# A change to a kernel

A Trainium2 kernel in raw Bass. Each change is traced through the code before it is run; then its result is given, and at the end why.

## The inputs

The reference program's inputs, by name, type and shape:

~~~text
x: float32 [4096, 256]
adj: bool [4096, 4096]
L0_gnn_masked_x: float32 [4096, 256]
L0_gnn_Wlq: float32 [256, 256]
L0_gnn_Wlk: float32 [256, 256]
L0_gnn_Wlv: float32 [256, 256]
L0_gnn_blv: float32 [256]
L0_gnn_Wgq: float32 [256, 256]
L0_gnn_Wgk: float32 [256, 256]
L0_gnn_Wgv: float32 [256, 256]
L0_gnn_bgv: float32 [256]
L0_gnn_Wes: float32 [256, 1]
L0_gnn_Wev: float32 [256, 256]
L0_gnn_bev: float32 [256]
L0_ffn_ln_g: float32 [256]
L0_ffn_ln_b: float32 [256]
L0_ffn_attn_w: float32 [256, 256]
L0_ffn_attn_b: float32 [256]
L0_ffn_gate_w: float32 [8, 256]
L0_ffn_fc1_w: float32 [8, 1024, 256]
L0_ffn_fc1_b: float32 [8, 1024]
L0_ffn_fc2_w: float32 [8, 256, 1024]
L0_ffn_fc2_b: float32 [8, 256]
L0_ffn_next_w: float32 [256, 256]
L0_ffn_next_b: float32 [256]
~~~

## The kernel

This version passes the check below. Parts that the changes do not touch are left out, as marked.

~~~python
import concourse.bass as bass
from concourse import mybir
from contextlib import ExitStack
fp32 = mybir.dt.float32
fp32r = mybir.dt.float32r
uint8 = mybir.dt.uint8
ALU = mybir.AluOpType
ACT = mybir.ActivationFunctionType
AX = mybir.AxisListType
N, D, E, HID = 4096, 256, 8, 1024
P = 128
KD = D // P
# ... lines 13 to 21 left out
WLV, WEV, WATT, WNEXT = range(4)
BLOCKS = E
KT = NT
TILES = BLOCKS * KT
LEAD = 5
LAG = KT + LEAD
# ... lines 28 to 30 left out
VRING = 3
def wait(engine, semaphore, value):
    if isinstance(value, int) and value <= 0:
        return
    engine.wait_ge(semaphore, value)
# ... lines 36 to 42 left out
def gnn_moe_kernel(nc, x, mx, mxT, adj, wlqT, wlkT, wgkT, wgqT, wgv, bgv, wes, wlv, blv, wev, bev,
# ... lines 44 to 51 left out
    whi_dram = scratch("whi_scratch", (P, 4, KD, D))
    wlo_dram = scratch("wlo_scratch", (P, 4, KD, D))
    kt_dram = scratch("kt_scratch", (BLOCKS, P, TG, D))
    ctx = ExitStack()
    with ctx:
# ... lines 57 to 74 left out
        def sem(name):
            return ctx.enter_context(nc.semaphore(name))
        settled = {}
        def settle(engine):
            if engine.engine not in settled:
                settled[engine.engine] = sem(f"settled_{len(settled)}")
            engine.sem_inc(settled[engine.engine], 1)
# ... lines 82 to 111 left out
        v_in = rings("v_in", [P, VRING, 2, 2 * D], fp32r)
# ... lines 113 to 134 left out
        table_in = rings("table_in", [P, 1])
        st6 = rings("st6", [P, TG, 6])
        mv = rings("mv", [P, 2, TG, 2])
        veps = rings("veps", [P, TG])
        mhalf = rings("mhalf", [P, TG])
        rstd = rings("rstd", [P, 2, TG])
        nmr = rings("nmr", [P, 2, TG])
        lng = rings("lng", [P, KD])
        lnb = rings("lnb", [P, KD])
        xsum = rings("xsum", [P, KD, NG])
        xtotal = rings("xtotal", [P, KD])
        def under_slot(first, last):
            return region(slots_at + first * SLOT, slots_at + (last + 1) * SLOT)
        qw = under_slot(15, 15)("qw", [P, KD, D])
        w_all = under_slot(16, 19)("w_all", [P, 4, KD, D])
        w_low = under_slot(20, 23)("w_low", [P, 4, KD, D], fp32r)
        w_high = under_slot(24, 27)("w_high", [P, 4, KD, D], fp32r)
        xg = under_slot(28, 31)("xg", [P, 2, TG, D])
        lnf = under_slot(32, 33)("lnf", [P, TG, D])
        wgv_in = under_slot(34, 34)("wgv_in", [P, KD, D])
        wq_in = under_slot(35, 36)("wq_in", [P, 2, KD, D])
        second = region(q_at + 6 * SLOT, q_at + 8 * SLOT)
        qw_hi = second("qw_hi", [P, KD, D], fp32r)
        qw_lo = second("qw_lo", [P, KD, D], fp32r)
        tops = region(rings_at, q_at)
        wlv0_b = tops("wlv0_b", [P, D])
        blv_row = tops("blv_row", [1, D])
        xbar_c = tops("xbar_c", [P, KD, P])
        ones = tops("ones", [P, P])
        share = tops("share", [P, P])
        before = region(flow_at, uT_at + 4 * SLOT)
        mg_lo = before("mg_lo", [P, 2, KD, CH], fp32r)
        mg_raw = nc.alloc_sbuf_tensor_at("mg_raw", [P, 2, KD, CH], fp32, offset=flow_at)
        mg_hi = before("mg_hi", [P, 2, KD, CH], fp32r)
        vst = before("vst", [P, TG, 2 * D], fp32r)
        before("unused", [P, CH])
        q_out = before("q_out", [P, KD, CH])
        mx0 = before("mx0", [P, TG, D])
        x_in = [sem(f"x_in{i}") for i in range(2)]
        mg_in = [sem(f"mg_in{i}") for i in range(2)]
        wq_loaded, wg_loaded, w_loaded, rows_loaded, wlv_loaded = (
            sem(n) for n in ("wq_loaded", "wg_loaded", "w_loaded", "rows_loaded", "wlv_loaded"))
        ident_ready, consts_ready, ones_ready = sem("ident_ready"), sem("consts_ready"), sem("ones_ready")
        stats_done, mv_ready, veps_ready, rstd_ready, ln_ready = (
            sem(n) for n in ("stats_done", "mv_ready", "veps_ready", "rstd_ready", "ln_ready"))
        nmr_ready, vhi_ready, vlo_ready, v_stored, tr_done, thi_ready, tlo_ready = (
            sem(n) for n in ("nmr_ready", "vhi_ready", "vlo_ready", "v_stored", "tr_done", "thi_ready", "tlo_ready"))
        mhi_ready, mlo_ready, mlo_0_ready, q_done, q_copied, q_stored = (
            sem(n) for n in ("mhi_ready", "mlo_ready", "mlo_0_ready", "q_done", "q_copied", "q_stored"))
        qw_done, qw_ready, qwhi_ready, qwlo_ready, gw_done, gw_ready = (
            sem(n) for n in ("qw_done", "qw_ready", "qwhi_ready", "qwlo_ready", "gw_done", "gw_ready"))
        xtotal_ready, xbar_ready, xbar_added, xbar_fixed, rows_done, attc_done, attg_ready = (
            sem(n) for n in ("xtotal_ready", "xbar_ready", "xbar_added", "xbar_fixed", "rows_done",
                             "attc_done", "attg_ready"))
        wlv_ready, whi_ready, wlo_ready, w_stored, row_ready = (
            sem(n) for n in ("wlv_ready", "whi_ready", "wlo_ready", "w_stored", "row_ready"))
        q0hi_ready, attcol_ready, wes_loaded, mx0_loaded = (sem(n) for n in ("q0hi_ready", "attcol_ready", "wes_loaded", "mx0_loaded"))
        q_loaded = [sem(f"q_loaded{i}") for i in range(2)]
        adj_in = [sem(f"adj_in{i}") for i in range(2)]
        v_loaded = [sem(f"v_loaded{i}") for i in range(VRING)]
        mx_loaded, qhi_ready, qlo_ready = sem("mx_loaded"), sem("qhi_ready"), sem("qlo_ready")
        def load_queries(sp, n):
# ... lines 197 to 204 stand in the diff
            sp.dma_start(mxt[:, :], mx[row:row + P]).then_inc(mx_loaded, 16)
        s_ps = [ps(ctx, f"s_ps{i}") for i in range(3)]
        u_ps = [ps(ctx, f"u_ps{k}") for k in range(KD)]
        kept_ps = ps(ctx, "kept_ps")
        mb_ps = ps(ctx, "mb_ps")
        mt_ps = ps(ctx, "mt_ps")
        tr_ps, q_ps = u_ps, [mb_ps, mt_ps]
        qw_ps, gw_ps, attc_ps = s_ps
        score_done, bias_ready, masked, kept, centred = (
            sem(n) for n in ("score_done", "bias_ready", "masked", "kept", "centred"))
        phi_ready, pall_ready, plo_ready, pv_done = (sem(n) for n in ("phi_ready", "pall_ready", "plo_ready", "pv_done"))
        late_low_ready = sem("late_low_ready")
        turned, local_ready, top_ready, spread_ready, spread_done = (
            sem(n) for n in ("turned", "local_ready", "top_ready", "spread_ready", "spread_done"))
        extra_dotted, extra_topped, gap_ready, extra_exped = (
            sem(n) for n in ("extra_dotted", "extra_topped", "gap_ready", "extra_exped"))
        u0_copied, u1_copied, uhigh_ready, ulow_ready, u_stored = (
            sem(n) for n in ("u0_copied", "u1_copied", "uhigh_ready", "ulow_ready", "u_stored"))
        sum_done, gsum_ready, den_ready, rden_ready, coef_ready, coef_stored = (
            sem(n) for n in ("sum_done", "gsum_ready", "den_ready", "rden_ready", "coef_ready", "coef_stored"))
        STEPS = TILES + LAG
        def ends_block(t):
            x = t - LAG
            return x // KT - 1 if x >= KT and x % KT == 0 else None
        def sum_bank(n):
            return kept_ps if n == BLOCKS - 1 else mt_ps
        LAST = TILES - KT
        FREED = TILES - SLOTS + 3
        def is_late(y):
            return y >= LAST + 4 and y % 3 == 2
        def late_lows(y):
            return sum(is_late(i) for i in range(y))
        def freed(slot):
            return TILES - SLOTS + slot + 4
        def centred_in(t):
            y = t - LAG + AHEAD
            if y < LAST:
                return [y] if y >= 0 else []
            i = y - LAST
            return [z for z in range(LAST + 3 * i // 2, LAST + 3 * (i + 1) // 2) if z < TILES]
        HR = 4
        WLEFT = 3
        xt_ps, vp_ps, ap_ps = s_ps[2], s_ps[0], s_ps[1]
        h_ps, y_ps, zp_ps = [mb_ps, mt_ps], u_ps, kept_ps
        keys = region(lnT_at, slots_at)
        raw = keys("raw", [P, HB, 2 * D])
        e_hi = keys("e_hi", [P, HB, 2 * D], fp32r)
        e_lo = keys("e_lo", [P, HB, 2 * D], fp32r)
        w_hi = keys("w_hi", [P, 4, KD, D], fp32r)
        w_lo = keys("w_lo", [P, 4, KD, D], fp32r)
        early = region(rings_at, flow_at)
        x1_mid = early("x1_mid", [P, TG, D])
        uT_hi = early("uT_hi", [P, KD, CH], fp32r)
        uT_lo = early("uT_lo", [P, KD, CH], fp32r)
        mT = early("mT", [P, KD, CH])
        mT_hi = early("mT_hi", [P, KD, CH], fp32r)
        mx4 = early("mx4", [P, TG, D])
        x4 = early("x4", [P, TG, D])
        nextb_b = early("nextb_b", [P, D])
        oldest = region(slots_at + (SLOTS - 3) * SLOT, rings_at)
        comb = oldest("comb", [P, 2, D])
        res = oldest("res", [P, TG, D])
        spent = region(slots_at, slots_at + (SLOTS - 3) * SLOT)
        resm = spent("resm", [P, 2, D])
        x1_next = spent("x1_next", [P, TG, D])
        kt = spent("kt", [P, TG, D])
        mT_lo = spent("mT_lo", [P, KD, CH], fp32r)
        xf = spent("xf", [P, TG, D])
        xn = spent("xn", [P, TG, D])
        xa = spent("xa", [P, 2, CH])
        nT_hi = spent("nT_hi", [P, KD, RUN], fp32r)
        nT_lo = spent("nT_lo", [P, KD, RUN], fp32r)
        xT_hi = spent("xT_hi", [P, 2, KD, CH], fp32r)
        xT_lo = spent("xT_lo", [P, 2, KD, CH], fp32r)
        h_hi = spent("h_hi", [P, HR, CH], fp32r)
        h_lo = spent("h_lo", [P, HR, CH], fp32r)
        yf = spent("yf", [P, KD, CH])
        flow = region(flow_at, uT_at)
        hf = flow("hf", [P, HR, CH])
        y_hi = flow("y_hi", [P, KD, CH], fp32r)
        y_lo = flow("y_lo", [P, KD, CH], fp32r)
        zt = flow("zt", [P, 2, 2, D])
        zg = flow("zg", [P, 2, 2, D])
        results = region(uT_at, uT_at + 4 * SLOT)
        o4 = results("o4", [P, 2, 2, D])
        x1_here = results("x1_here", [P, TG, D])
        u_loaded, mt_loaded, x_loaded, b_loaded, w_back, rows_back = (
            sem(n) for n in ("u_loaded", "mt_loaded", "x_loaded", "b_loaded", "w_back", "rows_back"))
        w_late = sem("w_late")
        raw_in = [sem(f"raw_in{i}") for i in range(4)]
        out_stored = [sem(f"out_stored{i}") for i in range(2)]
        (ehi_ready, elo_ready, mthi_ready, mtlo_ready, ktg_ready, kt_ready, kt_stored, kt_loaded,
         proj_done, comb_ready, vp_taken, resm_ready, x1_ready) = (sem(n) for n in (
             "ehi_ready", "elo_ready", "mthi_ready", "mtlo_ready", "ktg_ready", "kt_ready", "kt_stored", "kt_loaded",
             "proj_done", "comb_ready", "vp_taken", "resm_ready", "x1_ready"))
        (half_ready, cst_done, cmv_ready, cve_ready, crstd_ready, xn_ready, xf_ready, nt_done, nthi_ready, ntlo_ready,
         att_done, xft_done, xaf_ready, xa_ready, xthi_ready, xtlo_ready) = (sem(n) for n in (
             "half_ready", "cst_done", "cmv_ready", "cve_ready", "crstd_ready", "xn_ready", "xf_ready", "nt_done",
             "nthi_ready", "ntlo_ready", "att_done", "xft_done", "xaf_ready", "xa_ready", "xthi_ready", "xtlo_ready"))
        (fc1_done, gelu_done, hhi_ready, hlo_ready, y_half_done, fc2_done, y_ready, yhi_ready, ylo_ready, z_done, zt_ready, zg_ready,
         o_ready, x1_saved, x1_moved) = (sem(n) for n in (
             "fc1_done", "gelu_done", "hhi_ready", "hlo_ready", "y_half_done", "fc2_done", "y_ready", "yhi_ready", "ylo_ready",
             "z_done", "zt_ready", "zg_ready", "o_ready", "x1_saved", "x1_moved"))
        def last_layer_bank(e, m):
            return h_ps[0] if e == E - 1 and m == 1 else zp_ps
        with nc.Block() as block:
            @block.sync
            def _(sp):
                def load_weights(e, i):
                    wait(sp, elo_ready, 8 * e - 6 + 2 * i)
                    sp.dma_start(raw[:, 2 * i:2 * i + 2], wffn[e, :, 2 * i:2 * i + 2]).then_inc(raw_in[i], 16)
                def load_results(n):
                    sp.dma_start(uT_hi[:, :, :].bitcast(fp32), uhi_dram[n]).then_inc(u_loaded, 16)
                    sp.dma_start(uT_lo[:, :, :].bitcast(fp32), ulo_dram[n]).then_inc(u_loaded, 16)
                    sp.dma_start(coef4[:, :, :], coef_dram[n]).then_inc(u_loaded, 16)
                    sp.dma_start(kt[:, :, :], kt_dram[n]).then_inc(kt_loaded, 16)
                def load_inputs(n):
                    load_turned(n)
                    load_rows(n)
                def load_turned(n):
                    for m in range(2):
                        row = m * (N // 2) + n * RUN
                        sp.dma_start(mT[:, :, m * RUN:(m + 1) * RUN], mxT[:, bass.ds(row, RUN)].rearrange("(k p) q -> p k q", p=P)).then_inc(mt_loaded, 16)
                def load_rows(n):
                    for m in range(2):
                        row = m * (N // 2) + n * RUN
                        tiles = slice(2 * m, 2 * m + 2)
                        sp.dma_start(mx4[:, tiles], mx[bass.ds(row, RUN)].rearrange("(t p) d -> p t d", p=P)).then_inc(x_loaded, 16)
                        sp.dma_start(x4[:, tiles], x[bass.ds(row, RUN)].rearrange("(t p) d -> p t d", p=P)).then_inc(x_loaded, 16)
                def load_tokens(n):
                    wait(sp, x1_ready, 2 * n)
                    load_results(n)
                    load_inputs(n)
                def store(e):
                    for m in range(2):
                        sp.wait_ge(o_ready, 2 * e + m + 1)
                        sp.dma_start(out[bass.ds(m * (N // 2) + e * RUN, RUN)].rearrange("(t p) d -> p t d", p=P),
                                     o4[:, m]).then_inc(out_stored[m], 16)
                def save(n):
                    sp.wait_ge(x1_ready, 2 * n + 2)
                    wait(sp, x1_moved, 16 * n)
                    sp.dma_start(x1_mid[:, :, :], x1_next[:, :, :]).then_inc(x1_saved, 16)
                def first_loads(t):
                    if t == TILES:
                        sp.wait_ge(score_done, TILES)
                        sp.wait_ge(masked, TILES)
                        sp.dma_start(uT_hi[:, :, :].bitcast(fp32), uhi_dram[0]).then_inc(u_loaded, 16)
                    if t == TILES + 1:
                        sp.dma_start(uT_lo[:, :, :].bitcast(fp32), ulo_dram[0]).then_inc(u_loaded, 16)
                        sp.dma_start(coef4[:, :, :], coef_dram[0]).then_inc(u_loaded, 16)
                    if t == TILES + 3:
                        load_turned(0)
                    if t == TILES + 6:
                        sp.wait_ge(pall_ready, freed(4))
                        sp.dma_start(kt[:, :, :], kt_dram[0]).then_inc(kt_loaded, 16)
                    if t == TILES + 5:
                        sp.dma_start(w_hi[:, WLV:WEV + 1].bitcast(fp32), whi_dram[:, WLV:WEV + 1]).then_inc(w_back, 16)
                    if t == TILES + 7:
                        sp.dma_start(w_lo[:, WLV:WEV + 1].bitcast(fp32), wlo_dram[:, WLV:WEV + 1]).then_inc(w_back, 16)
                    if t == TILES + 9:
                        load_rows(0)
                    if t == TILES + 13:
                        sp.dma_start(w_hi[:, WATT].bitcast(fp32), whi_dram[:, WATT]).then_inc(w_back, 16)
                        sp.dma_start(w_lo[:, WATT].bitcast(fp32), wlo_dram[:, WATT]).then_inc(w_back, 16)
                    if t in (TILES + 15, TILES + 17, TILES + 19, TILES + 21):
                        load_weights(0, (t - TILES - 15) // 2)
                    if t == TILES + 23:
                        sp.dma_start(w_hi[:, WNEXT].bitcast(fp32), whi_dram[:, WNEXT]).then_inc(w_late, 16)
                        sp.dma_start(w_lo[:, WNEXT].bitcast(fp32), wlo_dram[:, WNEXT]).then_inc(w_late, 16)
                        sp.dma_start(nextb_b[:, :], next_b.partition_broadcast(P)).then_inc(rows_back, 16)
                    if t == TILES + 25:
                        save(0)
                    if t == TILES + 27:
                        load_tokens(1)
                def load_x(g):
                    sp.dma_start(xg[:, g % 2], x[g * CH:(g + 1) * CH].rearrange("(t p) d -> p t d", p=P)).then_inc(x_in[g % 2], 16)
                def load_masked(g):
                    for m in range(2):
                        row = m * (N // 2) + g * RUN
                        sp.dma_start(mg_raw[:, g % 2, :, m * RUN:(m + 1) * RUN],
                                     mxT[:, row:row + RUN].rearrange("(k p) q -> p k q", p=P)).then_inc(mg_in[g % 2], 16)
                def group(g):
                    if g == 0:
                        sp.wait_ge(qw_done, 1)
                        for n, w in enumerate((wgkT, wgqT)):
                            sp.dma_start(wq_in[:, n], kblocks(w)).then_inc(wg_loaded, 16)
                        for n, w in enumerate((wlv, wev, attn_wT, next_wT)):
                            sp.dma_start(w_all[:, n], kblocks(w)).then_inc(w_loaded, 16)
                        sp.dma_start(wlv0_b[:, :], wlv[0].partition_broadcast(P)).then_inc(wlv_loaded, 16)
                        sp.dma_start(blv_row[:, :], blv[None, :]).then_inc(wlv_loaded, 16)
                    if g + 2 < NG:
                        sp.wait_ge(ln_ready, g + 1)
                        load_x(g + 2)
                    if g + 2 < NG:
                        sp.wait_ge(q_done, 2 * g + 2)
                        load_masked(g + 2)
                    if g == 3:
                        sp.wait_ge(wlo_ready, 4)
                        sp.dma_start(whi_dram, w_high[:, :, :, :].bitcast(fp32)).then_inc(w_stored, 16)
                        sp.dma_start(wlo_dram, w_low[:, :, :, :].bitcast(fp32)).then_inc(w_stored, 16)
                    if g == 4:
                        sp.dma_start(wes_b[:, :], wes.partition_broadcast(P)).then_inc(wes_loaded, 16)
                        for m in range(2):
                            sp.dma_start(mx0[:, 2 * m:2 * m + 2],
                                         mx[m * (N // 2):m * (N // 2) + RUN].rearrange("(t p) d -> p t d", p=P)).then_inc(mx0_loaded, 16)
                        sp.dma_start(wgv_in[:, :, :], kblocks(wgv)).then_inc(wg_loaded, 16)
                        for dst, row in ((gv_b, bgv), (bev_b, bev)):
                            sp.dma_start(dst[:, :], row.partition_broadcast(P)).then_inc(rows_loaded, 16)
                    sp.wait_ge(vlo_ready, g + 1)
                    sp.dma_start(v_dram[g * TG:(g + 1) * TG].rearrange("t p c -> p t c"), vst[:, :, :].bitcast(fp32)).then_inc(v_stored, 16)
                    if g > 0:
                        sp.wait_ge(q_copied, 2 * g)
                        sp.dma_start(q_dram[g], q_out[:, :, :]).then_inc(q_stored, 16)
                    if g + 1 > 1:
                        wait(sp, bias_ready, 4 * g)
                        load_adjacency(sp, g + 1)
                load_x(0)
                for n, w in enumerate((wlqT, wlkT)):
                    sp.dma_start(wq_in[:, n], kblocks(w)).then_inc(wq_loaded, 16)
                load_masked(0)
                load_x(1)
                load_masked(1)
                sp.dma_start(lng[:, :], ln_g).then_inc(rows_loaded, 16)
                sp.dma_start(lnb[:, :], ln_b).then_inc(rows_loaded, 16)
                sp.dma_start(attnb_c[:, :], attn_b).then_inc(rows_loaded, 16)
                load_adjacency(sp, 0)
                load_adjacency(sp, 1)
                for g in range(NG):
                    group(g)
                sp.wait_ge(q_stored, 16 * (NG - 1))
                load_queries(sp, 1)
                load_masked_rows(sp, 1, 0)
                sp.wait_ge(v_stored, 16 * NG)
                sp.wait_ge(q_done, 2 * NG)
                for i in range(VRING):
                    load_values(sp, i)
                sp.dma_start(b1_c[:, :], b1).then_inc(b_loaded, 16)
                sp.dma_start(b2_c[:, :], b2).then_inc(b_loaded, 16)
                for t in range(KT, STEPS + 8):
                    n, k = divmod(t, KT)
# ... lines 445 to 454 stand in the diff
                        load_queries(sp, n + 1)
                    if k in (7, 13, 19, 25) and n < BLOCKS:
                        m = 4 * n + (k - 7) // 6 + 1
                        if m < 4 * BLOCKS:
                            sp.wait_ge(extra_dotted, 2 * m)
                            load_masked_rows(sp, m // 4, m % 4)
                    ended = ends_block(t - 3)
                    if ended is not None:
                        sp.wait_ge(ulow_ready, 2 * ended + 2)
                        sp.dma_start(uhi_dram[ended], uT_high[:, :, :].bitcast(fp32)).then_inc(u_stored, 16)
                        sp.dma_start(ulo_dram[ended], uT_low[:, :, :].bitcast(fp32)).then_inc(u_stored, 16)
                    ended = ends_block(t - 6)
                    if ended is not None:
                        sp.wait_ge(coef_ready, 3 * ended + 3)
                        sp.dma_start(coef_dram[ended], coefs[:, 0:3]).then_inc(coef_stored, 16)
                    ended = ends_block(t - 20)
                    if ended is not None and ended < BLOCKS - 1:
                        sp.wait_ge(kt_ready, 4 * ended + 4)
                        sp.dma_start(kt_dram[ended], kt_out[:, :, :]).then_inc(kt_stored, 16)
                for i in range(4):
                    load_weights(1, i)
                for e in range(E + 1):
                    if e + 2 < E:
                        load_tokens(e + 2)
                    if e > 0:
                        store(e - 1)
                    if e < E:
                        sp.wait_ge(x1_saved, 16 * e + 16)
                        if e == 0:
                            sp.wait_ge(kt_ready, 4 * BLOCKS)
                            sp.dma_start(kt_dram[BLOCKS - 1], kt_out[:, :, :]).then_inc(kt_stored, 16)
                            sp.wait_ge(kt_stored, 16 * BLOCKS)
                            sp.wait_ge(u_stored, 32 * BLOCKS)
                        wait(sp, o_ready, 2 * e)
                        sp.dma_start(x1_here[:, :, :], x1_mid[:, :, :]).then_inc(x1_moved, 16)
                    if e + 1 < E:
                        save(e + 1)
                    if e + 2 < E:
                        for i in range(4):
                            load_weights(e + 2, i)
                sp.wait_ge(w_stored, 32)
                sp.wait_ge(u_stored, 32 * BLOCKS)
                sp.wait_ge(coef_stored, 16 * BLOCKS)
                for m in range(2):
                    sp.wait_ge(out_stored[m], 16 * E)
            @block.gpsimd
            def _(pool):
                def bias_of(t):
                    if t % 4 == 0:
                        g = t // 4
                        pool.wait_ge(adj_in[g % 2], 16 * (g // 2) + 16)
                    wait(pool, masked, t - 1)
                    nc.gpsimd.tensor_scalar(bias[:, t % 2], adj8[:, t // 4 % 2, t % 4 * CH:(t % 4 + 1) * CH], -MASKED, MASKED,
                                            ALU.mult, ALU.add).then_inc(bias_ready, 1)
                def low_weight(y):
                    pool.wait_ge(phi_ready, y + 1)
                    pool.wait_ge(pall_ready, y + 1)
                    wait(pool, pv_done, y - 1)
                    nc.gpsimd.tensor_tensor(out=p_lo[:, y % 2], in0=p_all[:, y % 2], in1=p_hi[:, y % 3].bitcast(fp32),
                                            op=ALU.subtract).then_inc(plo_ready, 1)
                def low_queries(n, k):
                    pool.wait_ge(qhi_ready, n)
# ... lines 517 to 563 left out
                def low_weight_matrix(n):
                    pool.wait_ge(whi_ready, n + 1)
                    w = (WEV, WNEXT, WLV, WATT)[n]
# ... lines 567 to 604 left out
                for t in range(KT, STEPS):
                    n, k = divmod(t, KT)
                    if t > 0 and t + 1 < TILES:
                        bias_of(t + 1)
                    y = t - LAG + AHEAD
                    if 0 <= y < TILES and not is_late(y):
# ... lines 611 to 617 left out
                    beside(t - LAG - LAST)
# ... lines 619 to 645 left out
            def _(dve):
# ... lines 647 to 702 left out
                def take_second(n):
                    dve.wait_ge(pv_done, KT * n + KT)
# ... lines 705 to 721 left out
                def late_low(y):
                    dve.wait_ge(phi_ready, y + 1)
                    dve.wait_ge(pall_ready, y + 1)
                    wait(dve, pv_done, y - 1)
# ... lines 726 to 937 left out
                for t in range(KT, STEPS):
# ... lines 939 to 942 left out
                    y = t - LAG + AHEAD - 1
                    if 0 <= y < TILES and is_late(y):
# ... lines 945 to 949 left out
                    if t < TILES:
# ... lines 951 to 964 left out
                    beside(t - LAG - LAST)
# ... lines 966 to 976 left out
            def _(act):
                def exponentials(y):
                    act.wait_ge(centred, y + 1)
                    wait(act, pv_done, y - 2)
# ... lines 981 to 990 left out
                def take_first(n):
                    act.wait_ge(pv_done, KT * n + KT)
# ... lines 993 to 1100 left out
                        high(y_hi[:, k], yf[:, k], yhi_ready)
                def normalise(g):
                    act.wait_ge(nmr_ready, g + 1)
                    act.wait_ge(ones_ready, 1)
                    wait(act, tr_done, 2 * g)
                    wait(act, vlo_ready, g)
                    for j in range(TG):
                        last = nc.scalar.activation(lnf[:, j, 1:D], xg[:, g % 2, j, 1:D], ACT.Identity, scale=rstd[:, g % 2, j:j + 1],
                                                    bias=nmr[:, g % 2, j:j + 1])
                    last.then_inc(ln_ready, 1)
                def high_masked_group(g):
                    act.wait_ge(mg_in[g % 2], 32 * (g // 2) + 32)
                    wait(act, q_done, 2 * g - 2)
                    nc.scalar.activation(mg_hi[:, g % 2], mg_raw[:, g % 2], ACT.Copy).then_inc(mhi_ready, 1)
                def high_weight_matrix(w):
                    nc.scalar.activation(w_high[:, w], w_all[:, w], ACT.Copy).then_inc(whi_ready, 1)
                normalise(0)
                high_masked_group(0)
                act.wait_ge(qw_ready, 2)
                nc.scalar.activation(qw_hi[:, :, :], qw[:, :, :], ACT.Copy).then_inc(qwhi_ready, 1)
                for g in range(NG):
                    act.wait_ge(ln_ready, g + 1)
                    wait(act, v_stored, 16 * g)
                    nc.scalar.activation(vst[:, :, 0:D], lnf[:, :, :], ACT.Copy).then_inc(vhi_ready, 1)
                    for k in range(KD):
                        act.wait_ge(tr_done, 2 * g + k + 1)
                        nc.scalar.activation(lnT_hi[:, k, g * CH:(g + 1) * CH], tr_ps[k][:, :], ACT.Copy,
                                             accum_out=xsum[:, k, g:g + 1]).then_inc(thi_ready, 1)
                    if g == 0:
                        for k in range(KD):
                            act.wait_ge(q_done, k + 1)
                            nc.scalar.activation(q_hi[:, 0, k], q_ps[k][:, :], ACT.Copy).then_inc(q0hi_ready, 1)
                    if g + 1 < NG:
                        normalise(g + 1)
                        high_masked_group(g + 1)
                    if g == 0:
                        act.wait_ge(w_loaded, 64)
                        high_weight_matrix(WEV)
                        high_weight_matrix(WNEXT)
                        act.wait_ge(gw_done, 1)
                        nc.scalar.activation(wq_in[:, 0], gw_ps[:, :].rearrange("p (k n) -> p k n", k=KD), ACT.Copy).then_inc(gw_ready, 1)
                    if g == 1:
                        act.wait_ge(rows_loaded, 16 * 3)
                        act.wait_ge(attc_done, 1)
                        for k in range(KD):
                            nc.scalar.activation(w_all[:, WATT, k], w_all[:, WATT, k], ACT.Copy,
                                                 scale=lng[:, k:k + 1]).then_inc(attg_ready, 1)
                        act.wait_ge(wlv_ready, 3)
                        high_weight_matrix(WLV)
                        act.wait_ge(attg_ready, 2)
                        high_weight_matrix(WATT)
                    if g > 0:
                        wait(act, q_stored, 16 * (g - 1))
                        for k in range(KD):
                            act.wait_ge(q_done, 2 * g + k + 1)
                            nc.scalar.activation(q_out[:, k, :], q_ps[k][:, :], ACT.Copy).then_inc(q_copied, 1)
                high_queries(1)
                for t in range(KT, STEPS):
                    n, k = divmod(t, KT)
                    ended = ends_block(t)
                    if ended is not None:
                        take_first(ended)
# ... lines 1163 to 1168 stand in the diff
                        high_queries(n + 1)
                    ended = ends_block(t - 1)
                    if ended is not None:
                        high_result(ended)
                    ended = ends_block(t - 14)
                    if ended is not None:
                        scaled_rows(ended)
                    beside(t - LAG - LAST)
                nc.scalar.activation(table_in[:, :], ident[:, 0:1], ACT.Gelu)
                take_first(BLOCKS - 1)
                high_weights(0, 3)
                high_weights(0, 4)
                act.wait_ge(b_loaded, 32)
                for e in range(E):
                    expert(e)
                for m in range(2):
                    last_gelu(E - 1, m)
            @block.tensor
            def _(pe):
                def score(t):
                    n, k = divmod(t, KT)
                    if k == 0:
                        pe.wait_ge(qlo_ready, 2 * n + 2)
                    wait(pe, masked, t - 2)
                    ks = slice(k * P, (k + 1) * P)
                    split_product(nc, s_ps[t % 3][:, :], [(lnT_hi[:, d, ks], lnT_lo[:, d, ks]) for d in range(KD)],
                                  [(q_hi[:, n % 2, d], q_lo[:, n % 2, d]) for d in range(KD)]).then_inc(score_done, 1)
                def weigh(x):
                    n, k = divmod(x, KT)
                    i = x // 2
                    if k == 0:
                        wait(pe, u0_copied, n)
                        wait(pe, u1_copied, n)
                    if x % 2 == 0:
                        pe.wait_ge(v_loaded[i % VRING], 16 * (i // VRING) + 16)
                    pe.wait_ge(phi_ready, x + 1)
                    for d in range(KD):
                        for part in range(2):
                            at = part * D + d * P
                            nc.tensor.matmul(u_ps[d][:, :], v_in[:, i % VRING, x % 2, at:at + P], p_hi[:, x % 3],
                                             start=k == 0 and part == 0, stop=False)
                    if is_late(x):
                        pe.wait_ge(late_low_ready, late_lows(x + 1))
                    else:
                        pe.wait_ge(plo_ready, x + 1 - late_lows(x + 1))
                    for d in range(KD):
                        last = nc.tensor.matmul(u_ps[d][:, :], v_in[:, i % VRING, x % 2, d * P:(d + 1) * P], p_lo[:, x % 2],
                                                start=False, stop=k == LASTS)
                    last.then_inc(pv_done, 1)
                def turn_tops(n):
                    pe.wait_ge(kept, LASTS * n + LASTS)
                    if n == 0:
                        pe.wait_ge(row_ready, 2)
                    wait(pe, den_ready, n - 1)
                    for j in range(TG):
                        last = nc.tensor.transpose(mt_ps[:, j * P:(j + 1) * P], top_keys[:, j * P:(j + 1) * P], ident[:, :])
                    last.then_inc(turned, 1)
                def spread_tops(n):
                    pe.wait_ge(spread_ready, n + 1)
                    wait(pe, centred, KT * n)
                    for j in range(TG):
                        last = nc.tensor.transpose(mb_ps[:, j * P:(j + 1) * P], top_spread[:, j], ident[:, :])
                    last.then_inc(spread_done, 1)
                def add_up(n):
                    pe.wait_ge(u0_copied, n + 1)
                    pe.wait_ge(top_ready, min(n + 2, BLOCKS))
                    for j in range(TG):
                        last = nc.tensor.matmul(sum_bank(n)[:, j:j + 1], uT[0:1, 0, j * P:(j + 1) * P], ident[0:1, 0:1], start=True, stop=True)
                    last.then_inc(sum_done, 1)
                def parts(hi, lo, index, what):
                    return [(hi[:, index, k, what], lo[:, index, k, what]) for k in range(KD)]
                def project(n, tt):
                    if n == tt == 0:
                        pe.wait_ge(masked, TILES)
                        pe.wait_ge(w_back, 32)
                    if tt == 0:
                        pe.wait_ge(u_loaded, 48 * n + 48)
                        pe.wait_ge(mtlo_ready, n + 1)
                        wait(pe, xtlo_ready, 2 * n)
                    elif tt == 1:
                        wait(pe, xtlo_ready, 2 * n - 1)
                    else:
                        pe.wait_ge(vp_taken, 4 * n + tt - 1)
                    ts = slice(tt * P, (tt + 1) * P)
                    bank = (vp_ps, ap_ps)[tt % 2]
                    split_product(nc, bank[:, 0:D], [(uT_hi[:, k, ts], uT_lo[:, k, ts]) for k in range(KD)],
                                  parts(w_hi, w_lo, WLV, slice(None)))
                    split_product(nc, bank[:, D:2 * D], [(mT_hi[:, k, ts], mT_lo[:, k, ts]) for k in range(KD)],
                                  parts(w_hi, w_lo, WEV, slice(None))).then_inc(proj_done, 1)
                def turn(bank, tiles, q):
                    for k in range(KD):
                        for s in range(2):
                            last = nc.tensor.transpose(bank[:, k * RUN + s * P:k * RUN + (s + 1) * P],
                                                       tiles[:, 2 * q + s, k * P:(k + 1) * P], ident[:, :])
                    return last
                def turn_normed(n, q):
                    pe.wait_ge(xn_ready, 4 * n + 2 * q + 2)
                    if q == 0:
                        wait(pe, xaf_ready, 4 * n)
                    else:
                        pe.wait_ge(ntlo_ready, 2 * n + 1)
                    turn(xt_ps, xn, q).then_inc(nt_done, 1)
                def turn_first(n, q):
                    pe.wait_ge(xf_ready, 4 * n + 2 * q + 2)
                    if q == 0:
                        pe.wait_ge(vp_taken, 4 * n + 3)
                    else:
                        pe.wait_ge(ntlo_ready, 2 * n + 2)
                    turn((vp_ps, xt_ps)[q], xf, q).then_inc(xft_done, 1)
                def attend(n, q):
                    if n == q == 0:
                        pe.wait_ge(w_back, 64)
                    pe.wait_ge(ntlo_ready, 2 * n + q + 1)
                    if q == 0:
                        pe.wait_ge(vp_taken, 4 * n + 4)
                    else:
                        pe.wait_ge(xaf_ready, 4 * n + 2)
                    for m in range(KD):
                        ms = slice(m * P, (m + 1) * P)
                        last = split_product(nc, (ap_ps, vp_ps)[q][:, m * RUN:(m + 1) * RUN], parts(w_hi, w_lo, WATT, ms),
                                             [(nT_hi[:, k], nT_lo[:, k]) for k in range(KD)])
                    last.then_inc(att_done, 1)
                def first_layer(e, j):
                    pe.wait_ge(elo_ready, 8 * e + j + 1)
                    if j == 0:
                        pe.wait_ge(xtlo_ready, 2 * e + 2)
                    if e == 0 and j == 0:
                        pe.wait_ge(centred, TILES)
                    if e == 0 and j == 1:
                        pe.wait_ge(den_ready, BLOCKS - 1)
                    wait(pe, gelu_done, 8 * e + j - 1)
                    split_product(nc, h_ps[j % 2][:, :],
                                  [(e_hi[:, j, k * P:(k + 1) * P], e_lo[:, j, k * P:(k + 1) * P]) for k in range(KD)],
                                  [(xT_hi[:, e % 2, k], xT_lo[:, e % 2, k]) for k in range(KD)]).then_inc(fc1_done, 1)
                def second_layer(e, j):
                    pe.wait_ge(hlo_ready, 8 * e + j + 1)
                    if j == 0:
                        wait(pe, y_ready, 2 * e)
                    for k in range(KD):
                        ks = slice(D + k * P, D + (k + 1) * P)
                        last = split_product(nc, y_ps[k][:, :], [(e_hi[:, j, ks], e_lo[:, j, ks])],
                                             [(h_hi[:, j % HR], h_lo[:, j % HR])], start=j == 0, stop=j == HB - 1)
                        if j == HB - 1 and k == 0:
                            last.then_inc(y_half_done, 1)
                    last.then_inc(fc2_done, 1)
                def last_layer(e, m):
                    if m == 0:
                        pe.wait_ge(ylo_ready, 2 * e + 2)
                    if e == m == 0:
                        pe.wait_ge(w_late, 32)
                    bank = last_layer_bank(e, m)
                    if bank is zp_ps:
                        wait(pe, zt_ready, 4 * e + 2 * m)
                    for s in range(2):
                        ts = slice((2 * m + s) * P, (2 * m + s + 1) * P)
                        last = split_product(nc, bank[:, s * D:(s + 1) * D],
                                             [(y_hi[:, k, ts], y_lo[:, k, ts]) for k in range(KD)],
                                             parts(w_hi, w_lo, WNEXT, slice(None)))
                    last.then_inc(z_done, 1)
                def beside(i):
                    if i == 8:
                        project(0, 0)
                        project(0, 1)
                    if i == 9:
                        project(0, 2)
                        project(0, 3)
                    if i == 16:
                        turn_normed(0, 0)
                    if i == 17:
                        turn_first(0, 0)
                    if i == 19:
                        attend(0, 0)
                        turn_normed(0, 1)
                    if i == 23:
                        attend(0, 1)
                        turn_first(0, 1)
                def expert(e):
# ... lines 1346 to 1397 left out
                for g in range(NG + 1):
# ... lines 1399 to 1401 left out
                    if g == 0:
# ... lines 1403 to 1409 left out
                        for m in range(KD):
                            for k in range(KD):
                                last = nc.tensor.matmul(attc_ps[:, m:m + 1], w_all[:, WATT, k, m * P:(m + 1) * P], lnb[:, k:k + 1],
# ... lines 1413 to 1439 left out
                for t in range(KT, STEPS):
                    n, k = divmod(t, KT)
                    if t < TILES:
# ... lines 1443 to 1447 left out
                    if t >= LAG:
                        weigh(t - LAG)
# ... lines 1450 to 1452 left out
                    beside(t - LAG - LAST)
# ... lines 1454 to 1487 left out
~~~

## The check

Each version is built for the chip and then run in the instruction-level simulator with its race detector on. The run must end, and the outputs must be finite and agree with the reference within bounds. A version can fail by a data race, a semaphore race, a deadlock, NaN or inf, wrong values, a read of memory that it has not written, or a refusal by the build. The simulator fills memory that was never written with NaN and refuses most reads of bytes that still belong to an earlier tile.

## Change 1, to the kernel above

~~~diff
--- before.py
+++ after.py
@@ -197,8 +197,8 @@
             sp.dma_start(q_raw[:, n % 2], q_dram[n]).then_inc(q_loaded[n % 2], 16)
         def load_adjacency(sp, g):
             sp.dma_start(adj8[:, g % 2], adj[g // (KT // 4), g % (KT // 4)]).then_inc(adj_in[g % 2], 16)
-        def load_values(sp, i):
-            sp.dma_start(v_in[:, i % VRING].bitcast(fp32),
+        def load_values(engine, i):
+            engine.dma_start(v_in[:, i % VRING].bitcast(fp32),
                          v_dram[2 * i % KT:2 * i % KT + 2].rearrange("t p c -> p t c")).then_inc(v_loaded[i % VRING], 16)
         def load_masked_rows(sp, n, j):
             row = j // 2 * (N // 2) + n * RUN + j % 2 * P
@@ -445,10 +445,6 @@
                     if t % 4 == 0 and 2 <= t // 4 + 1 < TILES // 4:
                         sp.wait_ge(bias_ready, t)
                         load_adjacency(sp, t // 4 + 1)
-                    i = (t - LAG + 4) // 2
-                    if (t - LAG) % 2 == 0 and VRING <= i < TILES // 2:
-                        sp.wait_ge(pv_done, 2 * i - 4)
-                        load_values(sp, i)
                     first_loads(t)
                     if k == 1 and 1 <= n < BLOCKS - 1:
                         sp.wait_ge(score_done, KT * n)
@@ -1163,6 +1159,10 @@
                     y = t - LAG + AHEAD
                     if 0 <= y < TILES:
                         exponentials(y)
+                    i = (t - LAG + 4) // 2
+                    if (t - LAG) % 2 == 0 and VRING <= i < TILES // 2:
+                        act.wait_ge(pv_done, 2 * i - 4)
+                        load_values(act, i)
                     if n > 0 and k == 5 and n <= BLOCKS:
                         extra_weights(n - 1)
                     if k == 9 and n + 1 < BLOCKS:
~~~

### Trace

1. Hunk 1 renames the `load_values` parameter from `sp` to `engine`; `v_in`, `v_dram`, indices and the increment of `v_loaded[i % VRING]` by 16 are untouched. Hunk 2 removes from the sync loop the load of pair i and its `sp.wait_ge(pv_done, 2 * i - 4)`. Hunk 3 adds the same load and wait to the ScalarE loop, after `exponentials(y)` and before `extra_weights`.

2. Coverage. KT = 32, TILES = 256, LAG = 37. The sync prologue still issues i = 0, 1, 2. On act, t = 39 gives t-LAG = 2, i = 3. A middle trip t = 137 gives 100 and i = 52. The last is t-LAG = 250, t = 287, i = 127. STEPS = 293, so the act loop reaches it. Every pair is loaded once.

3. Slot reuse. Pair 3 writes slot 0, held by pair 0, tiles 0 and 1. The wait is `pv_done` 2, and `weigh(1)` ends with `last.then_inc(pv_done, 1)`. Pair 52 waits 100; slot 1 held pair 49, tiles 98 and 99. Pair 127 waits 250; pair 124 held tiles 248 and 249. Each overwrite follows its last reader, since matmuls complete in program order.

4. Semaphore. Are two queues adding to `v_loaded[0]` a race? PE waits 16 for pair 0, then produces `pv_done` 2, which act waits for before issuing pair 3. Two transfers never share a slot's count in flight; pair 3 meets the wait of 32, pair 126 in slot 0 meets 16*42+16 = 688. The DMA page of the Trainium skill warns of two in-flight DMAs on one semaphore; that does not arise.

5. DRAM source. Act's own waits on `v_stored` reach only 16*(NG-1) = 112, yet pair 3 reads `v_dram`. Is the last store ordered? Sync waits `v_stored` 16*NG before pair 0; its completion gives `v_loaded[0]`, PE waits on it, and act waits on `pv_done`. The chain holds. Whatever earlier buffer lay under `v_in` is ordered by the same chain, because the slot was already written by pairs 0 to 2.

6. Legality. The Trainium skill's DMA page allows plain copies from ACT on the hardware path. Both sides are fp32 after the bitcast, so there is no cast; 128 partitions as before.

7. Deadlock on act. At t, act waits for `pv_done` t-LAG, thus `weigh(t-LAG-1)`, which PE issues at trip t-1. It needs `phi_ready` t-LAG, already issued by act, and low weights from pool or dve at y below t-LAG. `exponentials(y)` just before waits `pv_done` y-2 = t-LAG+AHEAD-2. AHEAD is in left-out lines; at 2 or more the new wait is already implied, at 1 it is one tile tighter. Pair 3 is needed by `weigh(6)`, trip 43, four trips after its issue at 39, so act does not wait for its own load. `take_first(n)` earlier in a block-end trip waits for the same count, x, as the new wait.

8. Removed pacing on sync. Which later sync loads leaned on `pv_done`? `first_loads(256)` has `score_done` 256 and `masked` 256, covering the keys region and the query and bias rings under `early`. The `kt` load has `pall_ready` freed(4). `save(0)` and `load_tokens(1)` wait on `x1_ready`. Adjacency waits on `bias_ready`, masked rows on `extra_dotted`, result stores on `ulow_ready`.

9. Could `load_turned(0)` at 259 or `load_rows(0)` at 265 have needed the removed waits of 222 and 228? They write `mT`, `mx4`, `x4` in `region(rings_at, flow_at)`. The 29 KiB of `early` tiles may lie over adjacency, bias and the three query arrays; the bases are in left-out lines. All those have their readers behind `score_done` or `masked` as far as printed. A small buffer there read by the extra-key steps cannot be excluded.

10. DRAM reads in `first_loads`: `uhi_dram[0]` was stored near t = 72; later `ulow_ready` waits for blocks 1 to 5 remain on sync, and the reuse of `uT_high` presumably waits `u_stored`, in left-out lines. The removed wait names no DRAM store.

11. Weighing: no printed line yields a failure. The riskiest new access is act's write of `v_in` slot i%3, closed by `act.wait_ge(pv_done, 2 * i - 4)`. Residual risk is a race through the lost sync pacing. The forecast is a pass.

Verdict before the run: it passes the check (chance of passing: 80 in 100).

### Result

The version failed with a semaphore race.

~~~text
SemaphoreRace: PE (I-13462) waits for semaphore $196 w_back >= 32, which can be met by SP (I-496) (incremented it to 16), SP (I-499) (incremented it to 32) and also by SP (I-509) (incremented it to 48), SP (I-510) (incremented it to 64): on hardware the wait may pass after either.
~~~

## Trying a fix

PE I-13462 is the wait for `w_back` 32 in `project(0, 0)`. SP I-496 and I-499, the `WLV:WEV + 1` loads at trips 261 and 263, should meet it. I-509 and I-510, the two `WATT` loads at trip 269, raise the same semaphore to 48 and 64. SP issues all four with nothing tying the last two to PE's wait or to the first two completions. One queue does not order completions. A repair must put the `WATT` increments behind PE's wait. `proj_done` 1 comes from the product after it. Waiting there adds no semaphore; the other printed counts in `first_loads` are awaited in full or advanced behind `x1_ready`.

~~~diff
--- before.py
+++ after.py
@@ -365,4 +365,5 @@
                         load_rows(0)
                     if t == TILES + 13:
+                        sp.wait_ge(proj_done, 1)
                         sp.dma_start(w_hi[:, WATT].bitcast(fp32), whi_dram[:, WATT]).then_inc(w_back, 16)
                         sp.dma_start(w_lo[:, WATT].bitcast(fp32), wlo_dram[:, WATT]).then_inc(w_back, 16)
~~~

PE raises `proj_done` only after passing its wait for `w_back` 32, so both `WATT` increments now follow that wait. A deadlock is unlikely: the removed wait at trip 271 was `pv_done` 234, already behind `project(0, 0)` in PE order, and `WATT` itself is first needed by `attend(0, 0)`. The remaining risk is a second race from the lost pacing, in left-out readers of buffers loaded from trip 256 to 265. Chance of passing: 80 in 100.

The patched version passed the check.

The pass confirms that the wait for `proj_done` 1 cures the race. It does not show how a chip behaves, where the patched version was not run. The loads' overlap with `project(0, 0)` is given up. "awaited in full or advanced behind `x1_ready`" is too wide: `raw_in` advances behind `elo_ready`, and the waits on `raw_in`, `mt_loaded`, `x_loaded` and `kt_loaded` are in left-out lines, so the try guessed there. "A repair must put the `WATT` increments behind PE's wait" is too strict: ordering them after the increments from I-496 and I-499 would also satisfy the rule.

## Why change 1 failed

An increment that a wait for at least a count did not count is safe when it is ordered after that wait or after the increments that were counted. The check's message applies this rule. Before the change, the pacing held SP until `weigh(231)` was done, one tile short of PE's wait, so the pacing alone did not protect it. The Trainium skill's DMA page gives the harm: each load adds its 16 in pieces, and a later DMA on the same semaphore can fill the count before an earlier one lands. Stale weights are possible on a chip.

The trace in hindsight. Step 8 went wrong. It asked "Which later sync loads leaned on `pv_done`?" and checked the loads for memory reuse, not for semaphores that several loads share. Step 4 applied the DMA page's warning about two DMAs on one semaphore, but only to `v_loaded`.

The printed code showed the hazard: four `.then_inc(w_back, 16)` in `first_loads`, a wait for 32 in `project`, and a wait for 64 only in `attend`. The loads of `WATT` and PE's first wait both fall in trip 37 + 224 + 8 = 269. The SP waits left between trips 263 and 269, `ulow_ready` 14 at trip 264 and `coef_ready` 21 at trip 267, concern block 6 and do not follow PE's wait.

Step 11's "no printed line yields a failure" was therefore wrong. The access that it called riskiest, the `v_in` slot, held: the patched version keeps that load on act and passes. Its residual risk, "a race through the lost sync pacing", foresaw a race, but the step did not pursue it to a semaphore.

To carry over. When a change takes DMAs or a pacing wait off a DMA-issuing queue, list each semaphore that later loads on that queue share, and check what keeps each wait for a partial total from being met by the next load's increment; ordering that increment after the wait, as the patched version does, or after the increments which the wait counts, is enough.
